# A change to a kernel

A Trainium2 kernel in raw Bass. Each change is traced through the code before it is run; then its result is given, and at the end why.

## The inputs

The reference program's inputs, by name, type and shape:

~~~text
x: float32 [16, 512, 512]
ctx_1024: float32 [16, 512, 512]
mask_BxS2_bk0: bool [16, 512]
L0_attn_Wq: float32 [512, 512]
L0_attn_Wk: float32 [512, 512]
L0_attn_Wv: float32 [512, 512]
L0_attn_Wp: float32 [512, 512]
L0_attn_bp: float32 [512]
L0_attn_conv_w: float32 [512, 3]
L0_attn_conv_b: float32 [512]
L0_xattn_rms_scale: float32 [512]
L0_xattn_q_w: float32 [4, 512, 128]
L0_xattn_kv_w: float32 [2, 1, 512, 128]
L0_xattn_out_w: float32 [4, 128, 512]
L0_ffn_wf: float32 [512, 512]
L0_ffn_uf: float32 [512, 512]
L0_ffn_bf: float32 [512]
L0_ffn_wi: float32 [512, 512]
L0_ffn_ui: float32 [512, 512]
L0_ffn_bi: float32 [512]
L0_ffn_wc: float32 [512, 512]
L0_ffn_uc: float32 [512, 512]
L0_ffn_bc: float32 [512]
L0_ffn_wo: float32 [512, 512]
L0_ffn_uo: float32 [512, 512]
L0_ffn_bo: float32 [512]
L0_ffn_in_c: float32 [512]
~~~

## The kernel

This version passes the check below. Parts that the changes do not touch are left out, as marked.

~~~python
import math
from contextlib import ExitStack
import numpy as np
import concourse.bass as bass
from concourse import mybir
F32 = mybir.dt.float32
F32R = mybir.dt.float32r
U8 = mybir.dt.uint8
ALU = mybir.AluOpType
ACT = mybir.ActivationFunctionType
P = 128
class Scope(ExitStack):
# ... lines 13 to 22 left out
        self.sem, self.per, self.unit = nc.alloc_semaphore(name), per, unit
        ctx.semaphores.append(self.sem)
    def upto(self, b, k=None):
        k = self.per - 1 if k is None else k
        return (b * self.per + k + 1) * self.unit
class Ring:
# ... lines 29 to 31 left out
    def bank(self, n):
        return self.banks[n % len(self.banks)]
    def freed(self, s, n):
        for back in range(len(self.banks), 2 * len(self.frees), len(self.banks)):
            steps, prev = divmod(n - back, len(self.frees))
            event, k, lag = self.frees[prev]
            b = s + (steps - lag)
            if 0 <= b < self.batches:
                return event.sem, event.upto(b, k)
        return None
class Rota:
    def __init__(self, banks, frees, batches):
        self.banks, self.frees, self.batches = banks, frees, batches
    def bank(self, s, n):
        return self.banks[(s * len(self.frees) + n) % len(self.banks)]
    def freed(self, s, n):
        before = s * len(self.frees) + n - len(self.banks)
        while before >= -len(self.frees):
            step, job = divmod(before, len(self.frees))
            event, k, lag = self.frees[job]
            if 0 <= step - lag < self.batches:
                return event.sem, event.upto(step - lag, k)
            before -= len(self.banks)
        return None
class Item:
    def __init__(self, b, par):
        self.b, self.par = b, par
def pipeline(B, step, unroll=2):
# ... lines 60 to 64 left out
def pipeline3(B, step, unroll=2):
# ... lines 66 to 68 left out
def following(new, B, ahead=1):
# ... lines 70 to 84 left out
class Place:
    def __init__(self, nc, start):
        self.nc, self.offset = nc, start
    def tile(self, name, shape, dtype=F32):
        made = self.nc.alloc_sbuf_tensor_at(name, shape, dtype, offset=self.offset)
        self.offset += -(-math.prod(shape[1:]) * mybir.dt.size(dtype) // 32) * 32
        return made
    def split(self, name, shape):
        return Split(self.tile(name + "_hi", shape, F32R), self.tile(name + "_lo", shape, F32R))
def interleaved(row, c, chunks):
    return row.rearrange("p (m c) -> p c m", c=chunks)[:, c]
class Loader:
    def __init__(self, nc, ctx, tag, jobs, stages, chunks, ident, depth=2, spread=()):
        self.depth, self.spread = depth, spread
        self.jobs, self.stages, self.C, self.ident = jobs, stages, chunks, ident
# ... lines 100 to 105 left out
    def turn(self, pe, i, c, bank):
# ... lines 107 to 110 left out
        for o in range(self.C):
            raw = self.stages[i % len(self.stages)]
            part = interleaved(raw[:, o, :], c, self.C) if i in self.spread else raw[:, o, c * P:(c + 1) * P]
            mm = pe.transpose(bank[:, o * P:(o + 1) * P], part, self.ident[:, :])
# ... lines 115 to 121 left out
class Kernel:
    def __init__(self, nc, io, out, scratch1, scratch2):
        self.nc, self.io, self.out, self.x1, self.x2 = nc, io, out, scratch1, scratch2
        self.B, self.S, self.D = io["x"].shape
        self.C = self.D // P
        self.T = self.S // P
        self.place = Place(nc, -(-nc.sbuf_base // 32) * 32)
    def sb(self, ctx, name, shape, dtype=F32):
        return self.place.tile(name, shape, dtype)
# ... lines 131 to 134 left out
    def load_weights(self, tag, jobs, stage, first, rms_scale=None):
        nc, C, D = self.nc, self.C, self.D
        with Scope(self.nc) as ctx:
# ... lines 138 to 163 left out
            def _(pe):
                for i, (kind, parts, n, w) in enumerate(jobs):
# ... lines 166 to 168 left out
                    for c in range(C):
# ... lines 170 to 172 left out
                        for o in range(C):
                            mm = pe.transpose(banks[c][:, o * P:(o + 1) * P],
                                              stage[i % len(stage)][:, o, c * P:(c + 1) * P], self.ident[:, :])
# ... lines 176 to 194 left out
            def _(dve):
                first["dve"](dve)
                if rms_scale is not None:
                    dve.wait_ge(scale_in.sem, scale_in.upto(0))
                    dve.tensor_scalar(scale[:, :], scale[:, :], 1.0, None, ALU.add).then_inc(scale_one.sem, scale_one.unit)
# ... lines 200 to 230 left out
    def norm_variance(self, dve, N, b, kept=None):
# ... lines 232 to 237 left out
        dve.tensor_scalar(N.var_eps[:, :], mv[:, :, 1], 1e-5, None, ALU.add).then_inc(N.moments.sem, N.moments.unit)
# ... lines 239 to 249 left out
    def turn(self, pe, bank, src, c):
        for t in range(self.T):
            mm = pe.transpose(bank[:, t * P:(t + 1) * P], src[:, t, c * P:(c + 1) * P], self.ident[:, :])
        return mm
    def turn_interleaved(self, pe, bank, src, c):
        for t in range(self.T):
            mm = pe.transpose(bank[:, t * P:(t + 1) * P], interleaved(src[:, t, :], c, self.C), self.ident[:, :])
        return mm
    def shuffle(self, sp, to, src, event):
        for q in range(4):
            for r in range(4):
                sp.dma_start(to[32 * q:32 * (q + 1), :, r * P:(r + 1) * P],
                             src[32 * r:32 * (r + 1), :, q * P:(q + 1) * P]).then_inc(event.sem, event.unit)
    def turn_squares(self, dve, to, src, c):
        blocks = src[:, :, :].rearrange("p t (n c) -> p c (t n)", c=self.C)[:, c]
        return dve.transpose(to[:, c, :], blocks)
    def token_rows(self, dram, b):
        return dram[b, :, :].rearrange("(t p) d -> p t d", p=P)
    def constants(self, ctx):
        nc = self.nc
        self.ident = self.sb(ctx, "ident", [P, P])
        self.minus_half = self.sb(ctx, "minus_half", [P, 4])
        with Scope(self.nc) as c:
# ... lines 273 to 275 left out
            def _(pool):
                pool.memset(self.minus_half[:, :], -0.5)
                pool.memset(self.ident[:, :], 0.0).then_inc(zero.sem, zero.unit)
                pool.wait_ge(zero.sem, zero.upto(0))
                pool.affine_select(out=self.ident[:, :], in_=self.ident[:, :], compare_op=ALU.not_equal,
                                   fill=1.0, base=0, pattern=[[-1, P]], channel_multiplier=1)
    def phase_a(self, ctx):
        nc, io, B, C, T, D, S = self.nc, self.io, self.B, self.C, self.T, self.D, self.S
        HEADS = 16
        HD = D // HEADS
        HC = P // HD
        KVW = P + HC
        BLOCKS, IN_BANK = C * T, 3
        GROUPS = -(-BLOCKS // IN_BANK)
        blocks_of = lambda g: range(IN_BANK * g, min(IN_BANK * (g + 1), BLOCKS))
        with ExitStack() as held:
            sb = lambda n, s, d=F32: self.sb(ctx, f"a_{n}", s, d)
# ... lines 293 to 299 stand in the diff
            local0 = sb("local0", [P, C, S])
            xT = self.split(ctx, "a_xT", [P, C, S])
            local = [local0, sb("local1", [P, C, S])]
            v1 = sb("v1", [P, T, C, KVW])
            kv = sb("kv", [P, C, KVW])
            rden = sb("rden", [P, BLOCKS, HC])
            elu = sb("elu", [P, 2, D])
            self.place = Place(nc, self.base + 1024 * 152)
            z_sum = [sb(f"z_sum{i}", [P, S]) for i in range(2)]
# ... lines 309 to 317 stand in the diff
            N = self.norm_events(ctx, "a_ln")
            params = ev("params", 3, 16)
            first_in = [ev(f"first_in{t}", 1, 16) for t in range(T - 1)] + [N.loaded]
            built = ev("built", 6)
            shuffled, squared = ev("shuffled", 16, 16), ev("squared", C)
            xT_ps, xT_hi, xT_lo = ev("xT_ps", C), ev("xT_hi", C), ev("xT_lo", C)
            tap1, tap0, tap2 = ev("tap1", C), ev("tap0", C), ev("tap2", C)
# ... lines 325 to 331 stand in the diff
            self.a_x1, self.a_stored = x1_sb, stored
            def load(sp, b):
                if b == 1:
                    sp.wait_ge(xT_ps.sem, xT_ps.upto(0))
                if b >= 2:
                    sp.wait_ge(shuffled.sem, shuffled.upto(b - 2))
                sp.dma_start(x[:, :, :], self.token_rows(io["x"], b)).then_inc(N.loaded.sem, N.loaded.unit)
            def shuffle(sp, b):
                sp.wait_ge(N.normed.sem, N.normed.upto(b))
                if b >= 2:
                    sp.wait_ge(squared.sem, squared.upto(b - 2))
                self.shuffle(sp, x_shuffled, x, shuffled)
            def first_loads(sp):
                for t in range(T):
# ... lines 346 to 348 left out
                with nc.allow_non_contiguous_dma(reason="small parameters, once"):
                    sp.dma_start(conv_w[:, :, :], io["L0_attn_conv_w"].rearrange("(p c) k -> p c k", p=P)).then_inc(params.sem, params.unit)
                    sp.dma_start(conv_b[:, :], io["L0_attn_conv_b"].rearrange("(p c) -> p c", p=P)).then_inc(params.sem, params.unit)
                    sp.dma_start(bp[:, :], io["L0_attn_bp"].rearrange("(a n) -> a n", a=1).to_broadcast([P, D])).then_inc(params.sem, params.unit)
                raw.load(sp, WQ)
                raw.load(sp, WP)
            def first_masks(pool):
                keep = lambda ap, base, pattern, mult: pool.affine_select(
                    out=ap, in_=ap, compare_op=ALU.is_ge, fill=0.0, base=base, pattern=pattern, channel_multiplier=mult)
# ... lines 358 to 366 left out
                keep(own_head, HD - 1, [[0, 2], [HD, HC]], -1).then_inc(built.sem, built.unit)
                self.norm_power(pool, N, 0)
            def first_norm(dve):
                for t in range(T):
                    dve.wait_ge(first_in[t].sem, first_in[t].upto(0))
                    dve.bn_stats(N.st[:, t, :], x[:, t, :]).then_inc(N.moments.sem, N.moments.unit)
                self.norm_variance(dve, N, 0)
                self.norm_apply(dve, N, 0, x, N.scale, N.rstd)
            raw = Loader(nc, ctx, "aw", [(io[f"L0_attn_{n}"], w[n]) for n in ("Wk", "Wv", "Wq", "Wp")], (k, res, local[1], raw_p), C, self.ident, 3, spread=(0, 1, 2, 3))
            first = Rota(self.banks(held, "a_p", 5),
                         [(elu_out, t, 0) for t in range(T)] + [(v_sb, t, 0) for t in range(T)] + [(elu_out, T + c, 0) for c in range(C)]
                         + [(kv_sb, g, 0) for g in range(2)], B)
            K, V, Q, KV = 0, T, 2 * T, 2 * T + C
# ... lines 380 to 387 stand in the diff
                first_loads(sp)
                def step(new, old):
                    if following(new, B):
                        load(sp, new.b + 1)
                    if old:
                        if old.b >= 1:
                            sp.wait_ge(stored.sem, stored.upto(old.b - 1))
# ... lines 395 to 407 stand in the diff
                        self.b_load_x(sp, 0)
                        sp.wait_ge(z_f.sem, z_f.upto(B - 2))
                        self.b_load_query_weight(sp)
                        sp.wait_ge(kq_ps.sem, kq_ps.upto(B - 1))
                        self.b_load_memory_weight(sp)
                        sp.wait_ge(kv_ps.sem, kv_ps.upto(B - 1))
                        self.b_load_tables(sp)
                    if new and old:
                        sp.wait_ge(x1_sb.sem, x1_sb.upto(old.b))
                        sp.dma_start(self.token_rows(self.x1, old.b), res[:, :, :]).then_inc(stored.sem, stored.unit)
                pipeline(B, step)
            def store_last(sp):
                sp.wait_ge(x1_sb.sem, x1_sb.upto(B - 1))
                sp.dma_start(self.token_rows(self.x1, B - 1), res[:, :, :]).then_inc(stored.sem, stored.unit)
            self.a_store_last = store_last
            def gpsimd(pool):
# ... lines 424 to 426 left out
                def step(new, old):
# ... lines 428 to 431 left out
                    if old:
                        pool.wait_ge(res_in.sem, res_in.upto(old.b))
                        for t in range(T):
                            pool.tensor_tensor(res[:, t, :], res[:, t, :], bp[:, :], ALU.add).then_inc(res_bp.sem, res_bp.unit)
# ... lines 436 to 438 left out
            def scalar(act):
                def step(new, old):
# ... lines 441 to 461 left out
                    def z_high(c):
                        act.wait_ge(z_f.sem, z_f.upto(old.b, c))
# ... lines 464 to 466 left out
                        act.activation(z.high[:, c, :], z_sum[c % 2][:, :], ACT.Copy).then_inc(z_hi.sem, z_hi.unit)
# ... lines 468 to 515 left out
                def tokens_high(b, c):
                    if b == 0:
                        act.wait_ge(xT_ps.sem, xT_ps.upto(0, c))
                    else:
                        act.wait_ge(squared.sem, squared.upto(b - 1, c))
# ... lines 521 to 523 left out
                def middle_tap(b, c):
                    if b == 0:
                        act.wait_ge(xT_lo.sem, xT_lo.upto(b, c))
                    act.activation(local[b % 2][:, c, :], turned(b, c), ACT.Identity,
# ... lines 528 to 542 left out
            def residual(dve, b, t):
                dve.wait_ge(res_bp.sem, res_bp.upto(b, t))
                dve.wait_ge(out_ps.sem, out_ps.upto(b, t))
                dve.tensor_tensor(res[:, t, :], second.bank(b + 1, OUT + t)[:, :], res[:, t, :], ALU.add).then_inc(x1_sb.sem, x1_sb.unit)
            self.a_last_residual = lambda dve, t: residual(dve, B - 1, t)
            def vector(dve):
                first_norm(dve)
                def step(new, old):
# ... lines 551 to 554 left out
                    def elu_back(u):
# ... lines 556 to 559 left out
                                if new.b >= 1:
                                    dve.wait_ge(kv_ps.sem, kv_ps.upto(new.b - 1))
                            dst = k[:, u, :]
                        else:
                            if u == T and new.b >= 1:
                                dve.wait_ge(att_ps.sem, att_ps.upto(new.b - 1))
                            dst = q[:, u - T, :]
                        dve.scalar_tensor_tensor(out=dst, in0=bank[:, :], scalar=0.0, in1=elu[:, u % 2, :],
                                                            op0=ALU.max, op1=ALU.add).then_inc(elu_out.sem, elu_out.unit)
                    def attend(g):
                        n, blocks = len(blocks_of(g)), slice(blocks_of(g)[0], blocks_of(g)[-1] + 1)
                        bank = second.bank(s, ATT + g)[:, 0:n * KVW].rearrange("p (i e) -> p i e", i=n)
                        dve.wait_ge(att_ps.sem, att_ps.upto(old.b, g))
                        dve.tensor_scalar(rden[:, blocks, :], bank[:, :, P:KVW], 1e-6, None, ALU.max).then_inc(rden_sb.sem, rden_sb.unit)
# ... lines 574 to 583 stand in the diff
                        attend(0)
                    after = new.b + 1 if following(new, B) else None
                    if new:
                        elu_back(0)
                        weight_low(WV, 0)
                    if old is None:
                        outer_taps(0, 2)
                    if old:
                        attend(1)
                        attend(2)
                        attend(3)
                    if new:
                        elu_back(1)
                        weight_low(WV, 2)
# ... lines 598 to 610 left out
                        self.norm_tile(dve, N, after, x, 3)
                        self.norm_variance(dve, N, after)
                    if new is None:
                        for c in range(C):
                            self.b_memory_low(dve, c)
                    if new:
                        elu_back(3)
                        weight_low(WQ, 2)
                    if after:
                        self.norm_apply(dve, N, after, x, N.scale, N.rstd)
                    if new:
                        weight_low(WP, 0)
                        weight_low(WP, 2)
                    if old:
# ... lines 625 to 636 stand in the diff
                    if after:
                        dve.wait_ge(shuffled.sem, shuffled.upto(after - 1))
                        for c in range(C):
                            self.turn_squares(dve, turned_f, x_shuffled, c).then_inc(squared.sem, squared.unit)
                    if new is None:
                        self.b_normalise(dve)
                    if new:
                        for c in range(C):
                            elu_back(T + c)
                            if new.b == B - 1 and c == 1:
                                self.b_query_scale(dve)
                                self.b_norm_tile(dve, 0)
                                self.b_norm_tile(dve, 1)
                            if new.b == B - 1 and c == 2:
# ... lines 651 to 679 left out
                def outer_taps(b, c):
                    dve.wait_ge(tap1.sem, tap1.upto(b, c))
                    row, loc = turned(b, c), local[b % 2]
                    dve.scalar_tensor_tensor(out=loc[:, c, 1:S], in0=row[:, 0:S - 1], scalar=conv_w[:, c, 0:1],
                                                     in1=loc[:, c, 1:S], op0=ALU.mult, op1=ALU.add).then_inc(tap0.sem, tap0.unit)
                    dve.wait_ge(tap0.sem, tap0.upto(b, c))
                    dve.scalar_tensor_tensor(out=loc[:, c, 0:S - 1], in0=row[:, 1:S], scalar=conv_w[:, c, 2:3],
                                                     in1=loc[:, c, 0:S - 1], op0=ALU.mult, op1=ALU.add).then_inc(tap2.sem, tap2.unit)
# ... lines 688 to 699 left out
            def output(pe, b, t):
                if freed := second.freed(b + 1, OUT + t):
                    pe.wait_ge(*freed)
                bank = second.bank(b + 1, OUT + t)
# ... lines 704 to 709 left out
            def tensor(pe):
                pe.wait_ge(built.sem, built.upto(0))
                def step(new, old):
                    s = new.b if new else old.b + 1
                    def turn_weight(i, c):
                        if old is None:
                            raw.turn(pe, i, c, raw_bank(i, c))
                            raw.turn(pe, i, c + 1, raw_bank(i, c + 1))
                    def attend(t):
                        for c in range(C):
                            g, i = divmod(t * C + c, IN_BANK)
                            if t == 0 and c == 0:
                                if old.b == 0:
                                    pe.wait_ge(raw.split_lo.sem, raw.split_lo.upto(WP))
                                pe.wait_ge(elu_out.sem, elu_out.upto(old.b))
                                pe.wait_ge(kv_sb.sem, kv_sb.upto(old.b))
                            if i == 0 and (freed := second.freed(s, ATT + g)):
                                pe.wait_ge(*freed)
# ... lines 728 to 741 stand in the diff
                            if t:
                                self.b_turn_memory(pe, t - 1)
                        self.b_turn_memory(pe, C - 1)
                    if new:
                        for t in range(T):
                            if old:
                                attend(t)
                            if freed := first.freed(s, K + t):
                                pe.wait_ge(*freed)
                            if s == 0 and t >= 1:
                                pe.wait_ge(tap2.sem, tap2.upto(0, t - 1))
                            bank = first.bank(s, K + t)
                            for c in range(C):
# ... lines 755 to 757 left out
                            mm.then_inc(kq_ps.sem, kq_ps.unit)
                            turn_weight((WV, WQ)[t // 2], 2 * (t % 2))
                    for c in range(C):
                        if new:
                            t = c
                            if old is None and t == 0:
                                pe.wait_ge(raw.split_lo.sem, raw.split_lo.upto(WV))
                            if freed := first.freed(s, V + t):
                                pe.wait_ge(*freed)
                            if s == 0 and t == 0:
                                pe.wait_ge(tap2.sem, tap2.upto(0, C - 1))
                            bank = first.bank(s, V + t)
                            for i in range(C):
                                mm = product(pe, bank[:, :], xT[:, i, t * P:(t + 1) * P], w["Wv"][:, i, :], i == 0, i == C - 1)
# ... lines 772 to 779 stand in the diff
                        for o in range(C):
                            if freed := first.freed(s, Q + o):
                                pe.wait_ge(*freed)
                            bank = first.bank(s, Q + o)
                            for c in range(C):
                                mm = product(pe, bank[:, :], w["Wq"][:, c, o * P:(o + 1) * P], xT[:, c, :], c == 0, c == C - 1)
                            mm.then_inc(kq_ps.sem, kq_ps.unit)
                    if new:
                        pe.wait_ge(v_sb.sem, v_sb.upto(new.b))
                        pe.wait_ge(elu_out.sem, elu_out.upto(new.b, T - 1))
                        for g in range(2):
                            if freed := first.freed(s, KV + g):
                                pe.wait_ge(*freed)
                            bank = first.bank(s, KV + g)
# ... lines 794 to 816 left out
    def phase_b(self, ctx):
        nc, io, B, C, T, D, S = self.nc, self.io, self.B, self.C, self.T, self.D, self.S
        H, _, HD = io["L0_xattn_q_w"].shape
        BIG = 2.0 ** 100
        HALF = HD // 2
        J = H * T
        SLOTS = 4
        with ExitStack() as held:
            sb = lambda n, s, d=F32: self.sb(ctx, f"b_{n}", s, d)
            ev = lambda n, per=1, unit=1: Event(ctx, nc, f"b_{n}", per, unit)
            qw = self.split(ctx, "b_qw", [P, C, H * HD])
            kvw = self.split(ctx, "b_kvw", [P, C, 2 * HD])
            nT = self.split(ctx, "b_nT", [P, C, S])
            x = sb("x", [P, T, D])
            q = self.split(ctx, "b_q", [P, H, S])
            p = [self.split(ctx, f"b_p{i}", [P, T, S]) for i in range(2)]
            mem = sb("mem", [P, T, D])
            rope = sb("rope", [P, 4, S])
            soft = sb("soft", [P, SLOTS, S])
            ow = self.split(ctx, "b_ow", [P, H, D])
            k = [self.split(ctx, f"b_k{i}", [P, S]) for i in range(2)]
            v = [self.split(ctx, f"b_v{i}", [P, T, HD]) for i in range(2)]
            enc = self.split(ctx, "b_enc", [P, H, S])
            res = sb("res", [P, T, D])
            cos_q, sin_q = sb("cos_q", [P, S]), sb("sin_q", [P, S])
# ... lines 842 to 848 stand in the diff
            minus_top, row_sum, one_in_sum = sb("minus_top", [P, SLOTS]), sb("row_sum", [P, SLOTS]), sb("one_in_sum", [P, SLOTS])
            sumsq, mem_ms, mem_scale = sb("sumsq", [P, T]), sb("mem_ms", [P, T]), sb("mem_scale", [P, T])
            one_in_d, rms_eps = sb("one_in_d", [P, T]), sb("rms_eps", [P, T])
            n_sq, n_rms, n_scale = sb("n_sq", [P, T]), sb("n_rms", [P, T]), sb("n_scale", [P, T])
            N = self.norm_events(ctx, "b_ln")
# ... lines 854 to 860 stand in the diff
            qw_in, kvw_in, ow_in = ev("qw_in", H, 16), ev("kvw_in", 2, 16), ev("ow_in", 1, 16)
            w_hi, w_lo = ev("w_hi", 3 * C), ev("w_lo", 3 * C)
            QW, KVW, OW = 0, C, 2 * C
            mem_in, sq, ms, mem_n = ev("mem_in", 1, 16), ev("sq", T), ev("ms", 3), ev("mem_n", T)
            nscale = ev("nscale", 5)
            memT_ps, memT_hi, memT_lo = ev("memT_ps", C), ev("memT_hi", C), ev("memT_lo", C)
            kv_ps, v_hi, v_lo = ev("kv_ps", 2), ev("v_hi", 2), ev("v_lo", 2)
            k_rope = ev("k_rope", 8)
            kT_ps, k_hi, k_lo = ev("kT_ps"), ev("k_hi"), ev("k_lo")
            xT_ps, xT_hi, xT_lo = ev("xT_ps", C), ev("xT_hi", C), ev("xT_lo", C)
            q_ps, q_cos, q_swapped, q_sin, q_rope = ev("q_ps", H), ev("q_cos", H), ev("q_swapped", 2 * H), ev("q_sin", H), ev("q_rope", H)
            q_hi, q_lo = ev("q_hi", H), ev("q_lo", H)
            mask_in, mask_f = ev("mask_in", 1, 16), ev("mask_f")
            logit_ps, top_sb, p_exp, sum_one, p_norm = ev("logit_ps", J), ev("top_sb", J), ev("p_exp", J), ev("sum_one", J), ev("p_norm", J)
            pT_ps, p_hi, p_lo = ev("pT_ps", J), ev("p_hi", J), ev("p_lo", J)
            enc_ps, enc_hi, enc_lo = ev("enc_ps", H), ev("enc_hi", H), ev("enc_lo", H)
# ... lines 877 to 886 left out
            def load_mask(sp, b):
# ... lines 888 to 891 left out
                sp.dma_start(mask_u8[b % 2][:, :], io["mask_BxS2_bk0"][b, :].rearrange("(a s) -> a s", a=1).to_broadcast([P, S])).then_inc(mask_in.sem, mask_in.unit)
            def mem_power(pool, b):
# ... lines 894 to 896 left out
                pool.tensor_tensor(mem_ms[:, :], mem_ms[:, :], rms_eps[:, :], ALU.add).then_inc(ms.sem, ms.unit)
# ... lines 898 to 901 left out
            def x_power(pool, b):
# ... lines 903 to 908 left out
                pool.tensor_tensor(n_sq[:, :], n_rms[:, :], rms_eps[:, :], ALU.add).then_inc(nscale.sem, nscale.unit)
# ... lines 910 to 930 left out
            def load_query_weight(sp):
                for h in range(H):
# ... lines 933 to 937 left out
            def load_output_weight(sp):
                sp.dma_start(raw_ow[:, :, :], io["L0_xattn_out_w"].rearrange("n h d -> h n d")).then_inc(ow_in.sem, ow_in.unit)
# ... lines 940 to 943 left out
            def constants(pool):
                pool.memset(one_in_d[:, :], 1.0 / D)
# ... lines 946 to 956 left out
            def output_weight_high(act, h):
                if h == 0:
                    act.wait_ge(ow_in.sem, ow_in.upto(0))
                act.activation(ow.high[:, h, :], raw_ow[:, h, :], ACT.Copy).then_inc(w_hi.sem, w_hi.unit)
            def query_scale(dve):
                dve.wait_ge(scale_in.sem, scale_in.upto(0))
                dve.tensor_scalar(rms_one[:, :], rms_scale[:, :], 1.0, None, ALU.add).then_inc(scale_one.sem, scale_one.unit)
# ... lines 964 to 973 left out
            def output_weight_low(dve, h):
                dve.wait_ge(w_hi.sem, w_hi.upto(0, OW + h))
                dve.tensor_tensor(ow.low[:, h, :], raw_ow[:, h, :], ow[:, h, :].high_f32(), ALU.subtract).then_inc(w_lo.sem, w_lo.unit)
# ... lines 977 to 989 left out
            KV, TOKENS, OUT, KT = 0, 2, 3, 2 + 2 * T
            Q, MEM = KT + 1, KT + 1 + H
# ... lines 992 to 994 left out
            jobs += [(k_lo, 0, 0)] + [(q_cos, h, 0) for h in range(H)] + [(memT_lo, c, -1) for c in range(C)]
# ... lines 996 to 1009 left out
            def turn_memory(pe, s, b, c):
                if freed := turns.freed(s, MEM + c):
                    pe.wait_ge(*freed)
# ... lines 1013 to 1025 left out
            def tile(b, j):
                return (b * J + j) % SLOTS
# ... lines 1028 to 1106 left out
            def scalar(act):
                def step(s, new, old, fin):
# ... lines 1109 to 1126 left out
                    def values_high(g):
# ... lines 1128 to 1130 left out
                        act.activation(v[new.par].high[:, 2 * g:2 * g + 2, :],
# ... lines 1132 to 1138 left out
                    def keys_high():
# ... lines 1140 to 1142 left out
                        act.activation(k[new.par].high[:, :], turns.bank(s, KT)[:, :], ACT.Copy).then_inc(k_hi.sem, k_hi.unit)
# ... lines 1144 to 1228 left out
            def vector(dve):
                dve.wait_ge(params.sem, params.upto(0))
                def step(s, new, old, fin):
# ... lines 1232 to 1235 left out
                    def masked(b, j):
# ... lines 1237 to 1243 left out
                        dve.tensor_tensor_reduce(out=soft[:, at, :], in0=logit_banks[j % 2][:, :], in1=mask_row[b % 2][:, :],
                                                 scale=-1.0, scalar=3e38, op0=ALU.add, op1=ALU.min,
# ... lines 1246 to 1255 left out
                    def residual(t):
# ... lines 1257 to 1259 left out
                        dve.tensor_tensor(res[:, t, :], turns.bank(s, OUT + 2 * t)[:, :], res[:, t, :], ALU.add).then_inc(x2_sb.sem, x2_sb.unit)
# ... lines 1261 to 1263 left out
                    def keys(g):
# ... lines 1265 to 1267 left out
                        dve.tensor_tensor(v[new.par].low[:, tiles, :], bank[:, :, HD:2 * HD], v[new.par][:, tiles, :].high_f32(), ALU.subtract).then_inc(v_lo.sem, v_lo.unit)
# ... lines 1269 to 1275 left out
                        dve.tensor_tensor(k_f[:, tiles, :], k_f[:, tiles, :], swap, ALU.add).then_inc(k_rope.sem, k_rope.unit)
                    def keys_low():
                        dve.wait_ge(k_hi.sem, k_hi.upto(new.b))
                        dve.tensor_tensor(k[new.par].low[:, :], turns.bank(s, KT)[:, :], k[new.par][:, :].high_f32(), ALU.subtract).then_inc(k_lo.sem, k_lo.unit)
                    def mask():
# ... lines 1281 to 1283 left out
                        dve.tensor_scalar(mask_row[new.par][:, :], mask_u8[new.par][:, :], -1.0, BIG, ALU.add, ALU.mult).then_inc(mask_f.sem, mask_f.unit)
# ... lines 1285 to 1289 left out
                    def query_add(b, h):
                        dve.wait_ge(q_sin.sem, q_sin.upto(b, h))
                        dve.wait_ge(q_cos.sem, q_cos.upto(b, h))
                        dve.tensor_tensor(rope[:, h % 2, :], rope[:, h % 2, :], rope[:, 2 + h % 2, :], ALU.add).then_inc(q_rope.sem, q_rope.unit)
                    after = new.b + 1 if following(new, B) else None
                    for j in range(J):
# ... lines 1296 to 1374 left out
                        if s == B and j == 14:
# ... lines 1376 to 1378 left out
                            for c in range(C):
                                dve.tensor_scalar(self.c_start_f[:, c, :], self.c_start_f[:, c, :], self.c_in[:, c:c + 1], None,
                                                  ALU.add).then_inc(self.c_start_one.sem, self.c_start_one.unit)
# ... lines 1382 to 1394 left out
            def tensor(pe):
                def step(s, new, old, fin):
                    def bank_of(n):
                        if freed := turns.freed(s, n):
                            pe.wait_ge(*freed)
# ... lines 1400 to 1409 left out
                    def turn_p(j):
# ... lines 1411 to 1413 left out
                        for i in range(T):
                            mm = pe.transpose(pT_bank[:, i * P:(i + 1) * P], soft[:, tile(old.b, j), i * P:(i + 1) * P], self.ident[:, :])
                        mm.then_inc(pT_ps.sem, pT_ps.unit)
                    def encode(item, h, keys=range(T)):
# ... lines 1418 to 1422 left out
                        for i in keys:
                            mm = product(pe, enc_bank[:, :], v[item.par][:, i, :], p[h % 2][:, i, :], i == 0, i == T - 1)
# ... lines 1425 to 1442 left out
                    def out(t):
                        bank = bank_of(OUT + 2 * t)
# ... lines 1445 to 1448 left out
                        for h in range(H):
                            mm = product(pe, bank[:, :], enc[:, h, t * P:(t + 1) * P], ow[:, h, :], h == 0, h == H - 1)
                        mm.then_inc(out_ps.sem, out_ps.unit)
                    def turn_keys():
                        bank = bank_of(KT)
                        pe.wait_ge(k_rope.sem, k_rope.upto(new.b))
                        for t in range(T):
                            mm = pe.transpose(bank[:, t * P:(t + 1) * P], k_f[:, t, :], self.ident[:, :])
# ... lines 1457 to 1464 left out
                    for j in range(J):
# ... lines 1466 to 1503 left out
                        for i, c, bank in gate_weight(s, j) or ():
                            if (i, c) in ((0, 0), (0, 1), (4, 0), (4, 1)):
                                if freed := turns.freed(s, 2 * c):
                                    pe.wait_ge(*freed)
# ... lines 1508 to 1521 left out
    def phase_c(self, ctx):
        nc, io, B, C, T, D, S = self.nc, self.io, self.B, self.C, self.T, self.D, self.S
        GATES = "icf"
        with ExitStack() as held:
# ... lines 1526 to 1533 left out
            self.place = Place(nc, self.base + 1024 * 200)
# ... lines 1535 to 1562 left out
            def sync(sp):
                def step(new, old):
# ... lines 1565 to 1570 left out
                    if new and new.b == B - 1:
                        sp.wait_ge(turned_stored.sem, turned_stored.upto(B - 2))
                        out_w.load(sp, 1)
                        sp.dma_start(self.d_bo[:, :], io["L0_ffn_bo"].rearrange("(a n) -> a n", a=1).to_broadcast([P, D])).then_inc(self.d_bo_in.sem, self.d_bo_in.unit)
# ... lines 1575 to 1582 left out
            def scalar(act):
                def step(new, old):
# ... lines 1585 to 1590 left out
                    def split_new(j):
                        act.wait_ge(c_new.sem, c_new.upto(old.b, j))
                        act.activation(state[old.par].high[:, j, :], c_f[:, j, :], ACT.Copy).then_inc(c_hi.sem, c_hi.unit)
# ... lines 1594 to 1625 left out
            def vector(dve):
# ... lines 1627 to 1629 left out
                for c in range(C):
                    dve.tensor_scalar(c_f[:, c, :], c_f[:, c, :], c_in[:, c:c + 1], None, ALU.add).then_inc(start_f.sem, start_f.unit)
                dve.wait_ge(start_f.sem, start_f.upto(0))
                self.c_start_column(dve, 2, start_bank)
                def step(new, old):
# ... lines 1635 to 1639 left out
                    def update(j):
# ... lines 1641 to 1647 left out
                        dve.tensor_tensor(c_f[:, j, :], slot[0][:, :], slot[2][:, :], ALU.add).then_inc(c_new.sem, c_new.unit)
# ... lines 1649 to 1651 left out
                    def split_new(j):
                        dve.wait_ge(c_hi.sem, c_hi.upto(old.b, j))
                        dve.tensor_tensor(state[old.par].low[:, j, :], c_f[:, j, :], state[old.par][:, j, :].high_f32(), ALU.subtract).then_inc(c_lo.sem, c_lo.unit)
# ... lines 1655 to 1686 left out
            def tensor(pe):
                def step(new, old):
                    def part(j, weights, source, begins, ends):
                        for i, g in enumerate(GATES):
                            n = 3 * j + i
                            freed = gating.freed(old.b, n) if begins else None
                            if freed:
                                pe.wait_ge(*freed)
# ... lines 1695 to 1725 left out
                    def turn_output(i, first):
                        for c in (first, first + 1):
                            freed = turning.freed(B, c) if (i, first) == (0, 0) else None
                            if freed:
                                pe.wait_ge(*freed)
# ... lines 1731 to 1737 left out
                    else:
                        pe.wait_ge(xT_lo.sem, xT_lo.upto(old.b))
                        part(0, w, nT[old.par], True, False)
# ... lines 1741 to 1743 left out
                        part(0, u, state[1 - old.par], False, True)
                        if new is None:
                            turn_output(0, 2)
                        for j in range(1, C):
                            part(j, w, nT[old.par], True, False)
                            if new is None and j == 1:
                                turn_output(1, 0)
                            part(j, u, state[1 - old.par], False, True)
# ... lines 1752 to 1755 left out
    def phase_d(self, ctx):
        nc, io, B, C, T, D, S = self.nc, self.io, self.B, self.C, self.T, self.D, self.S
        X = 4
        with ExitStack() as held:
# ... lines 1760 to 1763 left out
            x = [sb(f"x{i}", [P, T, D]) for i in range(X)]
            self.place = Place(nc, self.base + 1024 * 48)
            turned = [sb("turned0", [P, C, S])] + self.d_turned[1:]
            nT = [self.d_nT0, self.split(ctx, "d_nT1", [P, C, S])]
            base = sb("base", [P, T, D])
            y = sb("y", [P, 2, D])
# ... lines 1770 to 1794 left out
            def sync(sp):
# ... lines 1796 to 1798 left out
                def step(new, old):
# ... lines 1800 to 1803 left out
                    if old and old.b < B - 1:
                        sp.wait_ge(out_sb.sem, out_sb.upto(old.b))
                        sp.dma_start(self.token_rows(self.out, old.b), x[old.par][:, :, :]).then_inc(stored.sem, stored.unit)
                    if old and old.b == B - 1:
                        for t in range(T):
                            sp.wait_ge(out_sb.sem, out_sb.upto(old.b, t))
                            sp.dma_start(self.token_rows(self.out, old.b)[:, t, :], x[old.par][:, t, :]).then_inc(stored.sem, stored.unit)
                pipeline(B, step, X)
                sp.wait_ge(stored.sem, stored.upto(B - 2 + T))
            def gpsimd(pool):
                def step(new, old):
                    if old and old.b < B - 1:
                        pool.wait_ge(rest_in.sem, rest_in.upto(old.b))
                        for t in range(T):
                            pool.wait_ge(y_tanh.sem, y_tanh.upto(old.b, t))
                            pool.tensor_tensor(x[old.par][:, t, :], x[old.par][:, t, :], y[:, t % 2, :], ALU.add).then_inc(out_sb.sem, out_sb.unit)
                pipeline(B, step, X)
            def scalar(act):
                def step(new, old):
                    for c in range(C):
                        if new and new.b >= 1:
# ... lines 1825 to 1830 left out
                            act.activation(nT[new.par % 2].high[:, c, :], turned[new.b % 3][:, c, :], ACT.Copy).then_inc(xT_hi.sem, xT_hi.unit)
# ... lines 1832 to 1836 left out
            def vector(dve):
                def add_bias():
                    dve.wait_ge(bo_in.sem, bo_in.upto(0))
                    for t in range(T):
                        dve.wait_ge(base_ps.sem, base_ps.upto(0, t))
                        dve.tensor_tensor(base[:, t, :], starting[t][:, :], bo[:, :], ALU.add).then_inc(base_sb.sem, base_sb.unit)
                    dve.wait_ge(base_sb.sem, base_sb.upto(0))
                def step(new, old):
                    if old and old.b == 0:
                        add_bias()
                    def low(c):
                        dve.wait_ge(xT_hi.sem, xT_hi.upto(new.b, c))
                        dve.tensor_tensor(nT[new.par % 2].low[:, c, :], turned[new.b % 3][:, c, :],
                                          nT[new.par % 2][:, c, :].high_f32(), ALU.subtract).then_inc(xT_lo.sem, xT_lo.unit)
                    def add_base(t):
# ... lines 1852 to 1854 left out
                        dve.tensor_tensor(y[:, t % 2, :], output.banks[t][:, :], base[:, t, :], ALU.add).then_inc(y_sb.sem, y_sb.unit)
                    def add_tokens(t):
# ... lines 1857 to 1859 left out
                        dve.tensor_tensor(x[old.par][:, t, :], x[old.par][:, t, :], y[:, t % 2, :], ALU.add).then_inc(out_sb.sem, out_sb.unit)
# ... lines 1861 to 1872 left out
            def tensor(pe):
                def take_over(event, item, k):
                    pe.wait_ge(event.sem, event.upto(item, k))
                def output_tile(b, t):
                    if b == 0:
                        take_over(*output_from[t])
                    if freed := output.freed(b, t):
                        pe.wait_ge(*freed)
# ... lines 1881 to 1901 left out
    def plan(self, ctx):
        nc, io, B, C, T, D, S = self.nc, self.io, self.B, self.C, self.T, self.D, self.S
        GATES = "icf"
        self.base = self.place.offset
        at = lambda kb: Place(nc, self.base + 1024 * kb)
        weights = at(0)
        self.c_w = {g: weights.split(f"c_w{g}", [P, C, D]) for g in GATES}
        self.c_u = {g: weights.split(f"c_u{g}", [P, C, D]) for g in GATES}
        raw = at(96)
        self.raw = [raw.tile(f"raw{i}", [P, C, D]) for i in range(2)]
        self.c_x = at(176).tile("c_x", [P, T, D])
# ... lines 1913 to 1919 left out
        self.d_wo = at(136).split("d_wo", [P, C, D])
        self.d_uo = Split(at(96).tile("d_uo_hi", [P, C, D], F32R), at(176).tile("d_uo_lo", [P, C, D], F32R))
        self.d_n0 = at(104).tile("d_n0", [P, T, D])
# ... lines 1923 to 1925 left out
        self.place = at(204)
# ... lines 1927 to 1931 left out
        ev = lambda n, per=1, unit=1: Event(ctx, nc, f"c_{n}", per, unit)
# ... lines 1933 to 1936 left out
        self.d_bo = self.sb(ctx, "d_bo", [P, D])
# ... lines 1938 to 1940 left out
        self.small = self.place.offset
        loader = lambda tag, jobs: Loader(nc, ctx, tag, jobs, self.raw, C, self.ident)
        self.c_loader = loader("cw", [(io[f"L0_ffn_{k}{g}"], t[g]) for k, t in (("w", self.c_w), ("u", self.c_u)) for g in GATES])
        self.d_loader = loader("dw", [(io["L0_ffn_wo"], self.d_wo), (io["L0_ffn_uo"], self.d_uo)])
    def run(self):
        with Scope(self.nc) as ctx:
            self.constants(ctx)
            self.plan(ctx)
            self.place = Place(self.nc, self.base)
            a = self.phase_a(ctx)
            self.place = Place(self.nc, self.base)
            b = self.phase_b(ctx)
            self.place = Place(self.nc, self.base + 1024 * 152)
            c = self.phase_c(ctx)
            self.place = Place(self.nc, self.base)
# ... lines 1956 to 1993 left out
    def c_turn(self, pe, b, c):
        if c == 0:
            pe.wait_ge(self.c_norm.normed.sem, self.c_norm.normed.upto(b))
        if freed := self.c_turning.freed(b, c):
            pe.wait_ge(*freed)
# ... lines 1999 to 2015 left out
    def c_start_column(self, dve, i, bank):
        diagonal = self.ident[:, :].rearrange("p (a n) -> p a n", a=1).to_broadcast([P, self.C, P])
# ... lines 2018 to 2020 left out
        dve.tensor_reduce(self.c_start_bias[:, i, :], self.c_diagonal[:, :, :], mybir.AxisListType.X, ALU.add).then_inc(self.c_start_sb.sem, self.c_start_sb.unit)
        dve.wait_ge(self.c_start_sb.sem, self.c_start_sb.upto(0, 3 * i + 1))
        dve.tensor_tensor(self.c_start_bias[:, i, :], self.c_start_bias[:, i, :], self.c_bias[:, i, :], ALU.add).then_inc(self.c_start_sb.sem, self.c_start_sb.unit)
# ... lines 2024 to 2029 left out
def tables(T, S, H):
    f32 = np.float32
    timescale = f32(10000.0) ** (f32(2.0 / H) * np.arange(H // 2, dtype=f32))
    angle = lambda start, n: (np.arange(start, start + n, dtype=f32)[:, None] / timescale).astype(f32)
    aq, ak, scale = angle(S, T).T, angle(0, S), f32(H ** -0.5)
# ... lines 2035 to 2041 left out
def kernel(**inputs):
# ... lines 2043 to 2046 left out
    B, S, D = inputs["x"].shape
    arrays.update({f"in_{n}": np.ascontiguousarray(t, np.float32)
                   for n, t in tables(S, inputs["ctx_1024"].shape[1], inputs["L0_xattn_q_w"].shape[2]).items()})
    io = {n[3:]: nc.dram_tensor(n, a.shape, mybir.dt.from_np(a.dtype), kind="ExternalInput").ap() for n, a in arrays.items()}
    out = nc.dram_tensor("out", (B, S, D), F32, kind="ExternalOutput").ap()
    x1, x2 = (nc.dram_tensor(n, (B, S, D), F32, kind="Internal").ap() for n in ("x1", "x2"))
    Kernel(nc, io, out, x1, x2).run()
    return run_bass_kernel_spmd(nc, [arrays], core_ids=[0]).results[0]["out"]
~~~

## The check

Each version is built for the chip and then run in the instruction-level simulator with its race detector on. The run must end, and the outputs must be finite and agree with the reference within bounds. A version can fail by a data race, a semaphore race, a deadlock, NaN or inf, wrong values, a read of memory that it has not written, or a refusal by the build. The simulator fills memory that was never written with NaN and refuses most reads of bytes that still belong to an earlier tile. The race detector takes semaphore waits and drains, with what follows from them, as order. Queue order serves between TensorE's matmuls and transposes, except in the row-tile case below; on another engine it does not order a compute instruction's write after an earlier compute instruction's read, whatever the distance. It also counts as data races, when nothing orders them, two engines on one PSUM bank and 32-partition quadrant, reads included; two matmuls from different row tiles of one tiling mode into one bank and quadrant; and two Pool instructions in which different Q7 cores both read or both write the same 16 partitions, the cores being counted from each operand's start partition. A wait on an engine's compute instruction covers its earlier compute instructions. Most reads of SBUF or PSUM bytes last written under another tensor's name are refused, padding included.

## Change 1, to the kernel above

~~~diff
--- before.py
+++ after.py
@@ -293,7 +293,7 @@
             ev = lambda n, per=1, unit=1: Event(ctx, nc, f"a_{n}", per, unit)
             w = {n: self.split(ctx, f"a_{n}", [P, C, D]) for n in ("Wq", "Wk", "Wv", "Wp")}
             q = sb("q", [P, C, S])
-            att = sb("att", [P, BLOCKS, P])
+            att = sb("att", [P, T, D])
             raw_p = Place(nc, self.place.offset).tile("a_raw_p", [P, C, D])
             z = self.split(ctx, "a_z", [P, C, S])
             x = sb("x", [P, T, D])
@@ -309,9 +309,11 @@
             bp = sb("bp", [P, D])
             x_shuffled = sb("x_shuffled", [P, T, D])
             turned_f = Place(nc, self.base + 1024 * 196).tile("a_turned_f", [P, C, S])
+            att_shuffled = Place(nc, self.base + 1024 * 184).tile("a_att_shuffled", [P, T, D])
             self.place = Place(nc, self.base + 1024 * 168)
             res = sb("res", [P, T, D])
             k = sb("k", [P, T, D])
+            self.place = Place(nc, self.base + 1024 * 166)
             kv_mask = sb("kv_mask", [P, 2, KVW])
             conv_w = sb("conv_w", [P, C, 3])
             conv_b = sb("conv_b", [P, C])
@@ -325,7 +327,8 @@
             kq_ps, v_ps = ev("kq_ps", T + C), ev("v_ps", T)
             elu_exp, elu_out = ev("elu_exp", 2 * (T + C)), ev("elu_out", T + C)
             v_sb, kv_ps, kv_sb = ev("v_sb", T), ev("kv_ps", 2), ev("kv_sb", 2)
-            att_ps, rden_sb, att_sb, attT_ps = ev("att_ps", GROUPS), ev("rden_sb", 2 * GROUPS), ev("att_sb", GROUPS), ev("attT_ps", C)
+            att_ps, rden_sb, att_sb = ev("att_ps", GROUPS), ev("rden_sb", 2 * GROUPS), ev("att_sb", GROUPS)
+            att_moved, attT = ev("att_moved", 16, 16), ev("attT", C)
             z_f, z_hi, z_lo = ev("z_f", C), ev("z_hi", C), ev("z_lo", C)
             out_ps, res_bp, x1_sb = ev("out_ps", T), ev("res_bp", T), ev("x1_sb", T)
             res_in, stored = ev("res_in", 1, 16), ev("stored", 1, 16)
@@ -380,8 +383,8 @@
             start_bank = lambda c: first.banks[c + 1]
             kq_bank = lambda s, u: first.bank(s, K + u if u < T else Q + u - T)
             second = Rota(self.banks(held, "a_r", 3),
-                          [(att_sb, g, 1) for g in range(GROUPS)] + [(z_f, c, 1) for c in range(C)] + [(x1_sb, t, 1) for t in range(T)], B)
-            ATT, TURNED, OUT = 0, GROUPS, GROUPS + C
+                          [(att_sb, g, 1) for g in range(GROUPS)] + [(x1_sb, t, 1) for t in range(T)], B)
+            ATT, OUT = 0, GROUPS
             raw_bank = lambda i, c: second.banks[(C * i + c) % 3]
             WK, WV, WQ, WP = range(4)
             def sync(sp):
@@ -395,13 +398,19 @@
                         else:
                             sp.wait_ge(raw.turned.sem, raw.turned.upto(WV))
                         sp.dma_start(res[:, :, :], self.token_rows(io["x"], old.b)).then_inc(res_in.sem, res_in.unit)
+                    if old:
+                        sp.wait_ge(att_sb.sem, att_sb.upto(old.b))
+                        if old.b >= 1:
+                            sp.wait_ge(attT.sem, attT.upto(old.b - 1))
+                        self.shuffle(sp, att_shuffled, att, att_moved)
                     if following(new, B):
                         shuffle(sp, new.b + 1)
                     if new and new.b == B - 1:
                         sp.wait_ge(shuffled.sem, shuffled.upto(B - 2))
                         self.b_load_mem(sp, 0)
+                        sp.wait_ge(tap2.sem, tap2.upto(B - 1))
                         self.b_load_scale(sp)
-                        sp.wait_ge(tap2.sem, tap2.upto(B - 1))
+                        sp.wait_ge(squared.sem, squared.upto(B - 2))
                         self.b_load_output_weight(sp)
                         sp.wait_ge(stored.sem, stored.upto(0))
                         sp.wait_ge(v_ps.sem, v_ps.upto(B - 1))
@@ -574,10 +583,10 @@
                         dve.wait_ge(rden_sb.sem, rden_sb.upto(old.b, 2 * g))
                         dve.reciprocal(rden[:, blocks, :], rden[:, blocks, :]).then_inc(rden_sb.sem, rden_sb.unit)
                         if g == 0 and old.b >= 1:
-                            dve.wait_ge(attT_ps.sem, attT_ps.upto(old.b - 1))
+                            dve.wait_ge(att_moved.sem, att_moved.upto(old.b - 1))
                         dve.wait_ge(rden_sb.sem, rden_sb.upto(old.b, 2 * g + 1))
                         heads = lambda ap: ap.rearrange("p i (h e) -> p i h e", h=HC)
-                        dve.tensor_tensor(heads(att[:, blocks, :]), heads(bank[:, :, 0:P]),
+                        dve.tensor_tensor(heads(att[:, :, :].rearrange("p t (c n) -> p (t c) n", c=C)[:, blocks, :]), heads(bank[:, :, 0:P]),
                                           rden[:, blocks, :].unsqueeze(3).broadcast_to([P, n, HC, HD]), ALU.mult).then_inc(att_sb.sem, att_sb.unit)
                     s = new.b if new else old.b + 1
                     if old:
@@ -625,12 +634,15 @@
                         def z_low(c):
                             dve.wait_ge(z_hi.sem, z_hi.upto(old.b, c))
                             dve.tensor_tensor(z.low[:, c, :], z_sum[c % 2][:, :], z[:, c, :].high_f32(), ALU.subtract).then_inc(z_lo.sem, z_lo.unit)
+                        dve.wait_ge(att_moved.sem, att_moved.upto(old.b))
                         for c in range(C):
-                            dve.wait_ge(attT_ps.sem, attT_ps.upto(old.b, c))
-                            dve.wait_ge(tap2.sem, tap2.upto(old.b, c))
                             if c >= 2 or old.b >= 1:
                                 dve.wait_ge(z_lo.sem, z_lo.upto(*divmod(old.b * C + c - 2, C)))
-                            dve.tensor_tensor(z_sum[c % 2][:, :], second.bank(s, TURNED + c)[:, :], local[old.par][:, c, :], ALU.add).then_inc(z_f.sem, z_f.unit)
+                            squares = att_shuffled[:, :, :].rearrange("p t (n c) -> p c (t n)", c=C)[:, c]
+                            dve.transpose(z_sum[c % 2][:, :], squares).then_inc(attT.sem, attT.unit)
+                            dve.wait_ge(attT.sem, attT.upto(old.b, c))
+                            dve.wait_ge(tap2.sem, tap2.upto(old.b, c))
+                            dve.tensor_tensor(z_sum[c % 2][:, :], z_sum[c % 2][:, :], local[old.par][:, c, :], ALU.add).then_inc(z_f.sem, z_f.unit)
                             if c >= 1:
                                 z_low(c - 1)
                         z_low(C - 1)
@@ -728,14 +740,6 @@
                             mm = pe.matmul(second.bank(s, ATT + g)[:, i * KVW:(i + 1) * KVW], q[:, c, t * P:(t + 1) * P], kv[:, c, :], start=True, stop=True)
                             if t * C + c == blocks_of(g)[-1]:
                                 mm.then_inc(att_ps.sem, att_ps.unit)
-                    def turn_att(c):
-                        if freed := second.freed(s, TURNED + c):
-                            pe.wait_ge(*freed)
-                        pe.wait_ge(att_sb.sem, att_sb.upto(old.b))
-                        for t in range(T):
-                            heads = att[:, t * C:(t + 1) * C, :].rearrange("p c n -> p (c n)")
-                            mm = pe.transpose(second.bank(s, TURNED + c)[:, t * P:(t + 1) * P], interleaved(heads, c, C), self.ident[:, :])
-                        mm.then_inc(attT_ps.sem, attT_ps.unit)
                     if new is None:
                         for t in range(T):
                             attend(t)
@@ -772,8 +776,6 @@
                             mm.then_inc(v_ps.sem, v_ps.unit)
                             if t < 2:
                                 turn_weight(WP, 2 * t)
-                        if old:
-                            turn_att(c)
                     if new:
                         if old is None:
                             pe.wait_ge(raw.split_lo.sem, raw.split_lo.upto(WQ))
@@ -842,7 +844,8 @@
             cos_k, sin_k = sb("cos_k", [P, T, HD]), sb("sin_k", [P, T, HD])
             k_swap = sb("k_swap", [P, S])
             k_f = sb("k_f", [P, T, HD])
-            mask_u8 = [sb(f"mask_u8{i}", [P, S], U8) for i in range(2)]
+            mask_place = Place(nc, self.base + 1024 * 196)
+            mask_u8 = [mask_place.tile(f"b_mask_u8{i}", [P, S], U8) for i in range(2)]
             mask_row = [sb(f"mask_row{i}", [P, S]) for i in range(2)]
             unused_sq = [sb(f"unused_sq{i}", [P, D], mybir.dt.bfloat16) for i in range(2)]
             carrier = sb("carrier", [P, SLOTS])
@@ -854,7 +857,7 @@
             rms_scale, rms_one = sb("rms_scale", [P, C]), sb("rms_one", [P, C])
             self.place = Place(nc, self.base + 1024 * 104)
             raw_qw, raw_kvw = sb("raw_qw", [P, C, H * HD]), sb("raw_kvw", [P, C, 2 * HD])
-            raw_ow = Place(nc, self.base + 1024 * 196).tile("b_raw_ow", [P, H, D])
+            raw_ow = Place(nc, self.base + 1024 * 158).tile("b_raw_ow", [P, H, D])
             params = ev("params", 4, 16)
             built = ev("built")
             scale_in, scale_one = ev("scale_in", 1, 16), ev("scale_one")
~~~

### Trace

1. Diff, hunk by hunk.
 - `att` becomes [P, T, D]. It is 8 KiB, as before.
 - New `att_shuffled` sits at 184 KiB. `kv_mask`, `conv_w`, `conv_b` and the norm smalls move from 184 to 166 KiB.
 - Event `attT_ps` goes. `att_moved` (16 of 16) and `attT` (C) come.
 - Rota `second` loses its 4 `z_f` jobs and `OUT` becomes GROUPS.
 - `sync` gains the att shuffle. `b_load_scale` moves behind the `tap2` wait. `b_load_output_weight` gets a `squared` wait.
 - DVE `attend` waits on `att_moved` and writes through a rearranged view.
 - The z section transposes on DVE into `z_sum`, then adds in place.
 - PE loses `turn_att` and its calls.
 - B's `mask_u8` moves to 196 KiB and `raw_ow` from 196 to 158 KiB.

2. Map of phase A. C=T=4 and D=S=512 fit the constants; HD=32, HC=4, KVW=132, BLOCKS=16, GROUPS=6. In KiB: w 0-64, q 64-72, att 72-80, z 80-96 (raw_p 80-88), x 96-104, local0 104-112, xT 112-128, local1 128-136. Then v1, kv, rden and elu end near 150.6; z_sum 152-156, bp 156-158, x_shuffled 158-166, res 168-176, k 176-184, att_shuffled 184-192, turned_f 196-204.

3. Do the smalls fit in 166-168? In bytes: kv_mask 2·132·4 = 1056, conv_w 48→64, conv_b 16→32, sum 1152 of 2048. The norm tiles then have 896 bytes. Their allocation is left out. Statistics [P,4,6] take 96 and the few [P,4] tiles 32 each, so what is visible fits.

4. Is the new transposition the same function? The shuffle gives to[32q+j, t, 128r+m] = src[32r+j, t, 128q+m]. The view takes column (t, n) of feature 4n+c. A 32×32 block transpose gives out[32q+i, 128t+32r+j] = to[32q+j, t, 128r+4i+c] = src[32r+j, t, 128q+4i+c]. That is token 128t+32r+j and feature 4(32q+i)+c, so partition p holds feature 4p+c. The removed `interleaved(heads, c, C)` transpose gave the same. The view merges, since 128·4 = 512 = the t step. The values agree.

5. Is the operand legal? `dve.transpose(z_sum[c % 2][:, :], squares)` has SBUF on both sides and 128×512, divisible by 32, in the same shape as `turn_squares`. The `att` write view, "p t (c n) -> p (t c) n", has uniform step 128, so `[:, blocks, :]` addresses the same bytes as before.

6. att, write and read. SP waits `att_sb.upto(old.b)`, the sixth group, before the 16 DMAs. For batch 0, `att_moved.upto(0)` is 256, and DVE waits for that full count before the transposes. Batch 1: `attend(0)` waits `att_moved.upto(0)` before overwriting att. For the last batch the sequence is the same. Could increments of two batches mix? Batch b's DMAs follow `attT.upto(b-1)`, which follows DVE's wait on 256·b. The counts cannot mix.

7. att_shuffled, overwrite. SP waits `attT.upto(old.b - 1)`, whose increments sit on the reading transposes. That closes it.

8. z_sum. For c=0, b=0 there is no wait and nothing earlier. For c=2 the wait is `z_lo` for c=0, which followed `z_hi` for c=0, so both readers are done. For b=1, c=0 it is divmod(2,4) = (0,2), the right slot. The transpose is followed by `attT.upto(old.b, c)` before the in-place add, so the same-engine read after write is held by a semaphore. ACT reads only after `z_f`.

9. Deadlock? SP in step s: load, res load, then a wait on `att_sb(old.b)`, then `shuffle(new.b+1)`. DVE reaches `attend(5)` needing PE's `att_ps`, and for the norm the load that SP issued earlier. DVE waits for `shuffled` only after the z section, and the printed lines put nothing from later in SP's list before `att_sb`. At new.b = B-1, SP's `z_f(B-2)` wait stands after the att shuffle is issued. The final step issues the shuffle too. No cycle is visible.

10. PSUM rota. There are now 10 jobs on 3 banks. OUT+0 looks back to job 3 (`att_sb` 3), OUT+3 to job 6 (`x1_sb` 0), and ATT+0 of s to (s-1, job 7), `x1_sb.upto(s-2, 1)`, with lag 1. Job s=1, g=0 finds no valid step, but PE then waits `raw.split_lo.upto(WP)`, covering the raw banks. The last OUT banks are (10B+6+t)%3 against (14B+10+t)%3 before, equal only for B≡2 mod 3. How phase B takes over those banks is left out.

11. Waits that left with `turn_att`. PE's `att_sb(old.b)`: PE no longer reads att; the OUT banks have their own waits. DVE's `attT_ps` also vouched for earlier PE work and, through it, for DVE's reads of `turned_f` before `turn_squares` overwrites it. Now `att_moved` ← SP ← `att_sb` covers the same DVE instructions before `attend(5)`. For z against the earlier batch's output matmuls, `att_ps(old.b)` and `out_ps` come from later or equal PE positions. Closed on the printed lines.

12. local. `z_f` reads after `tap2.upto(old.b, c)`. The next middle tap on that slot comes behind ACT's `squared.upto(b - 1, c)`, and `squared` follows the z section on DVE.

13. raw_ow at 158-166 over x_shuffled. `squared` has no batch 0, so `squared.upto(B - 2)` is batch B-1, the last transpose of x_shuffled. In B the range lies inside enc (152-168). Does enc get written while raw_ow is read? `output_weight_low` increments `w_lo`; the encode of batch 0 needs p parts made by ACT and DVE one step later. Where the output-weight split is called is left out; if in step 0, the chain closes.

14. mask_u8 at 196-197 over turned_f. SP now waits `tap2.upto(B - 1)` before scale and everything after, and `tap1` precedes `tap2`. Only `b_load_mem` is ahead, in 96-104. B's later life of 196-204, where `plan` may place phase C tiles, is left out.

15. B over att_shuffled: k_swap 184-186, k_f 186-188, mask_row 188-192; unused_sq starts at 192. The cos/sin tables loaded early end at 184. DVE writes k_f and mask_row after its own `attT` waits, so the final shuffle is not disturbed.

16. Weighing. No printed line shows a fault. The riskiest new access is the load of `raw_ow` over x_shuffled, which `sp.wait_ge(squared.sem, squared.upto(B - 2))` closes. What remains are unseen handovers: the last OUT banks, enc over raw_ow, and phase C tiles near mask_u8. If one of them is broken, a data race would likely be met first. The forecast is a pass.

Verdict before the run: it passes the check (chance of passing: 75 in 100).

### Result

The version passed the check. It also gave the right result on a Trainium2 chip.

## Why change 1 passed

A near version read memory that it had not written, or went out of bounds:

~~~text
RuntimeError: Attempt to read data for sbuf tensor a_kv_mask_163 (id: 86) accessed memory that's potentially conflicting with
  - b_raw_ow_233 (line 89, 
~~~

From that version to this one:

~~~diff
--- before.py
+++ after.py
@@ -858,5 +858,5 @@
             self.place = Place(nc, self.base + 1024 * 104)
             raw_qw, raw_kvw = sb("raw_qw", [P, C, H * HD]), sb("raw_kvw", [P, C, 2 * HD])
-            raw_ow = Place(nc, self.base + 1024 * 160).tile("b_raw_ow", [P, H, D])
+            raw_ow = Place(nc, self.base + 1024 * 158).tile("b_raw_ow", [P, H, D])
             params = ev("params", 4, 16)
             built = ev("built")
~~~

The tightest fit is the output weight, loaded while phase A still runs. In the code `raw_ow` is 8 KiB. At 158 KiB it covers 158-166, exactly `x_shuffled`, and stops where `kv_mask` now begins (`Place(nc, self.base + 1024 * 166)`). The last readers of `x_shuffled` are the DVE transposes that increment `squared`. There are C(B-1) of them, and `sp.wait_ge(squared.sem, squared.upto(B - 2))` waits for exactly that many before `self.b_load_output_weight(sp)`.

The near version put `raw_ow` at 160 KiB, so it covered 160-168 and with it `kv_mask`. The waits printed just ahead of its load are on `tap2` and `squared`. SP's wait on `kv_ps` comes after the load, and nothing ahead of the load waits for the last batch's `kv_sb`. The message names the pair: a read of `a_kv_mask` found bytes belonging to `b_raw_ow`. The reading instruction is left out; likely it is the masking of the last batch's KV products.

The deciding rule is the check's own: most reads of bytes last written under another tensor's name are refused. So an early load may cover only tensors whose last reads are ordered ahead of it, here by its waits.

The trace in hindsight. The forecast was right. Steps 3 and 13 decided it: the small tensors start at 166 and, on the sizes visible, end before 168, and `raw_ow` at 158-166 lies over `x_shuffled` behind `squared.upto(B - 2)`. Step 13 did not remark that the upper end, 166, is also what spares `kv_mask`. Steps 3, 10, 11, 13 and 14 leaned on left-out lines: the norm tiles' sizes, the takeover of the last OUT banks, other waits on `turned_f`, when `output_weight_low` runs against `enc`, and later tiles near `mask_u8`. The pass and the right result on the chip show no failure from these in the runs made.

To carry over. When a next-phase tile is loaded early over the current phase's memory, add up both of its ends in bytes and, for every tensor it touches, match the last read to a wait ahead of the load; a small tensor moved in the same change counts too.
